# A change to a kernel

A Trainium2 kernel in raw Bass. Each change is traced through the code before it is run; then its result is given, and at the end why.

## The inputs

From the reference program:

~~~python
kernel_name = 'mk_adj_preln_d1_adj_256_38f0bc'
_drawn_inputs = setup_inputs
def setup_inputs(seed: int = 0):
    np.random.seed(seed)
    _w = jnp.asarray
    def _rec_inputs():
        import jax
        import jax.numpy as jnp
        _gk = jax.random.key(seed)
        x = -0.000929 + 1 * jax.random.normal(jax.random.fold_in(_gk, 1), (8192, 256), jnp.float32)
        _a = jax.random.bernoulli(jax.random.fold_in(_gk, 2), 0.000976562, (8192, 8192))
        _a = jnp.logical_or(_a, jnp.swapaxes(_a, -1, -2))
        _a = jnp.logical_or(_a, jnp.eye(8192, dtype=bool))
        adj = _a.astype(jnp.int32)
        return x, adj
    x, adj = _rec_inputs()
    def _L0_gnn_setup():
        import jax, jax.numpy as jnp
        import numpy as np
        HEADS = 4
        OUT_DIM = 64
        NEG_SLOPE = 0.2
        key = jax.random.key(seed)
        k1, k2, k3, k4 = jax.random.split(key, 4)
        n, in_dim = (4096, 256)
        x = jax.random.normal(k1, (n, in_dim), dtype=jnp.float32)
        adj = jax.random.randint(k2, (n, n), 0, 2, dtype=jnp.int32)
        W = jax.random.normal(k3, (in_dim, HEADS * OUT_DIM), dtype=jnp.float32) * 0.05
        att = jax.random.normal(k4, (HEADS, 2 * OUT_DIM), dtype=jnp.float32) * 0.05
        return {'x': x, 'adj': adj, 'W': W, 'att': att}
    _L0_gnn_all = _L0_gnn_setup()
    _L0_gnn_in = {k: v for k, v in _L0_gnn_all.items() if k in ('W', 'att', )}
    del _L0_gnn_all
    return {
        "x": x,
        "adj": adj,
        "L0_gnn_W": _L0_gnn_in["W"],
        "L0_gnn_att": _L0_gnn_in["att"],
    }
def setup_inputs(seed=0):
    import zlib
    import numpy as np
    out = dict(_drawn_inputs(seed))
    spreads = {}
    factors = {'L0_gnn_att': 3.781}
    for name, (base, spread) in spreads.items():
        noise = np.random.default_rng([zlib.crc32(name.encode()), seed]).standard_normal(out[name].shape)
        drawn = base * np.exp(spread * noise) if base else spread * noise
        out[name] = jnp.asarray(drawn.astype(out[name].dtype))
    for name, factor in factors.items():
        out[name] = (out[name] * factor).astype(out[name].dtype)
    return out
~~~

## The kernel

This version passes the check below. Parts that the changes do not touch are left out, as marked.

~~~python
import concourse.bass as bass
from concourse import mybir
from contextlib import ExitStack
def gat_kernel(nc: bass.Bass, x: bass.AP, adj: bass.AP, W: bass.AP, att: bass.AP, out: bass.AP):
    f32, f16, bf16 = mybir.dt.float32, mybir.dt.float16, mybir.dt.bfloat16
    f8, u8, u16, u32, i32 = (mybir.dt.float8e5, mybir.dt.uint8, mybir.dt.uint16, mybir.dt.uint32,
                             mybir.dt.int32)
    ALU, ACT, AX = mybir.AluOpType, mybir.ActivationFunctionType, mybir.AxisListType
    P = 128
    N, C = x.shape
    H = att.shape[0]
    D = att.shape[1] // 2
    KC = C // P
    WE = C + 2 * H
    PAIR = 2 * P
    NT = N // PAIR
    NR = N // P
    IT = 8
    F = IT * P
    NI = N // F
    G1 = D + 1
    GW = 2 * G1
    GP = 136
    DVE_CMP = (3, 5, 7)
    BT = 8
    NB = NT // BT
    SLOTT = 2
    NS = BT // SLOTT
    NC = 8
    NM = 4
# ... lines 31 to 36 stand in the diff
    HUGE = 2.0 ** 80
    LEAST = 2.0 ** -40
    LEAK = 0.2
    EPS = 1e-5
    BITS = 0x78787878
    SIGNS = 0x80808080
    TWOS = 0x40404040
    pack = nc.dram_tensor("pack", [H, NS * NB, P, PKB], u8).ap()
# ... lines 45 to 47 left out
    adj_t = adj.rearrange("(t p b) j -> p t b j", p=P, b=2)
    ctx = ExitStack()
    with ctx:
        def sb(name, shape, dt):
            return ctx.enter_context(nc.sbuf_tensor(name, shape, dt))
        def sem(name):
            return ctx.enter_context(nc.semaphore(name))
        adjT = sb("adjT", [P, 2, NT, 2 * F], u8)
        raw = sb("raw", [P, 2, IT, PAIR], i32)
        nat = sb("nat", [P, 2, IT, PAIR], u8)
        wslot = sb("wslot", [P, NS, PKB], u8)
        plus = sb("plus", [P, NC, 2 * F], u8)
        minus = sb("minus", [P, NM, 2 * F], u8)
        srep = sb("srep", [P, 2, F], f32)
        bias = sb("bias", [P, H, NR], f32)
        hbias = sb("hbias", [P, 2, NR], f32)
        accs = sb("accs", [P, 2 * IT, GW], f32)
# ... lines 65 to 67 left out
        coef = sb("coef", [P, NI * H + 1, IT, 2], f32)
        ident = sb("ident", [P, P], f32)
        identb = sb("identb", [P, P], bf16)
        oneb = sb("oneb", [P, GW], bf16)
        small = sb("small", [P, 32], f32)
        hsb = adjT[:, 1, :, :].rearrange("p t f -> p (t f)").bitcast(f32).rearrange(
            "p (r c) -> p r c", c=C)
        scr = plus[:, :, :].rearrange("p a b -> p (a b)").bitcast(f32)
        hn = scr[:, 0:2 * C].rearrange("p (b c) -> p b c", b=2)
        hnT = scr[:, 2 * C:4 * C].rearrange("p (b c) -> p b c", b=2)
        attb = scr[:, 1024:1536]
        wtmp = scr[:, 1536:2048]
        wsq = scr[:, 2048:2560].rearrange("p (k c) -> p k c", k=KC)
        ones = scr[:, 2560:2688]
        sTs = scr[:, 2688:3200]
        x32 = scr.rearrange("p (s m r g) -> p s m r g", s=NPB, m=2, g=D)
        osc = minus[:, :, :].rearrange("p a b -> p (a b)").bitcast(f32)
        wext = osc[:, 0:KC * WE].rearrange("p (k c) -> p k c", k=KC)
        meta = osc[:, KC * WE:KC * WE + H * 16 * METAW].rearrange("p (h s w) -> p h s w", h=H, w=METAW)
        stats = osc[:, 1168:1168 + 6 * NR].rearrange("p (r s) -> p r s", s=6)
        mean, var, nmr, tmp, std, rstd = (osc[:, 1552 + NR * k:1552 + NR * (k + 1)] for k in range(6))
        asc = accs[:, :, :].rearrange("p a b -> p (a b)")
        sd = asc[:, 0:2 * H * NR].rearrange("p (k r) -> p k r", k=2 * H)
        vv = asc[:, 512:1024].rearrange("p (m h r) -> p m h r", m=2, h=H)
        gg = asc[:, 1024:1536].rearrange("p (m h r) -> p m h r", m=2, h=H)
        pw = asc[:, 1536:1792]
        pat = asc[:, 1792:1856]
        pat_b = pat.bitcast(f8)
# ... lines 96 to 103 stand in the diff
        tp = ctx.enter_context(nc.psum_tensor("tp", [P, 2, F], bf16))
        def group(m, r):
            return acc[:, 3 * m + r // 3, (r % 3) * GP:(r % 3) * GP + GW]
        def rows_in(bank):
            return range(3 * (bank % 3), min(3 * (bank % 3) + 3, IT))
        w_ld, att_ld = sem("w_ld"), sem("att_ld")
        x_ld = [sem(f"x_ld{k}") for k in range(4)]
        raw_ld = [sem(f"raw_ld{k}") for k in range(2)]
        const_rdy, wext_rdy = sem("const_rdy"), sem("wext_rdy")
        norm_rdy, nmax_rdy, nsq_rdy = sem("norm_rdy"), sem("nmax_rdy"), sem("nsq_rdy")
        stats_rdy, var_rdy, std_rdy, rstd_rdy = sem("stats_rdy"), sem("var_rdy"), sem("std_rdy"), sem("rstd_rdy")
        hn_rdy = sem("hn_rdy")
        hT_ps = sem("hT_ps")
        hT_rdy = sem("hT_rdy")
        h_ps = sem("h_ps")
        h_rdy = sem("h_rdy")
        sd_rdy = sem("sd_rdy")
        nat_rdy = sem("nat_rdy")
        tp_rdy = sem("tp_rdy")
        adjT_rdy = sem("adjT_rdy")
# ... lines 124 to 133 left out
        pk_st = [sem(f"pk_st{k}") for k in range(NPB)]
# ... lines 135 to 147 left out
        def weights_of(s, m):
            return packs[s][:, :, 0:XB].bitcast(f16).rearrange("p k (r m g) -> p k r m g", m=2, g=GP)[:, :, :, m, :]
        def lows(s):
            return acc[:, 2 * (s % 2):2 * (s % 2) + 2, 0:CT * D]
        block = ctx.enter_context(nc.Block())
        def hold(eng, s, v):
            eng.wait_ge(s, v)
            eng.sem_inc(gate, 1)
        def chunk(c4, s):
            return c4 // (NCH // NPB), (c4 % (NCH // NPB)) * (2 * NPB) + 2 * s
        def blocks(eng, body):
            with eng.Fori(0, NI - 1) as ib:
                body(ib, True)
            body(NI - 1, False)
        def heads(eng, ib, at_head, at_body):
            with eng.Fori(0, H // 2) as hp:
                for odd in range(2):
# ... lines 165 to 167 left out
                    with eng.Fori(1, NB) as tb:
                        at_body(odd, g, tb, False)
        @block.sync
        def _(sp):
            sp.dma_start(wext[:, :, 0:C], W.rearrange("(k p) n -> p k n", p=P)).then_inc(w_ld, 16)
            sp.dma_start(attb, att.rearrange("h d -> (h d)").partition_broadcast(P)).then_inc(att_ld, 16)
            for k in range(4):
# ... lines 175 to 190 stand in the diff
            sp.wait_ge(sT_st, 16)
            sp.dma_start(srep[:, 0, :], srow[0, 0:F].partition_broadcast(P)).then_inc(s_ld[0], 16)
            with sp.Fori(0, H * NCH // NPB) as c4:
                for s in range(NPB):
                    hold(sp, hi_rdy, c4 * (2 * NPB) + (2 * s + 10))
                    hold(sp, lo_rdy, c4 * NPB + (s + 5))
                    hold(sp, lom_rdy, c4 * NPB + (s + 3))
                    hold(sp, meta_cp, c4 * (3 * NPB) + (3 * s + 3))
# ... lines 199 to 212 stand in the diff
                    hold(sp, steps, g * NT + NC)
                    sp.dma_start(srep[:, 1 - odd, :],
                                 srow[nxt % H, bass.ds((nxt // H) * F, F)].partition_broadcast(P)
                                 ).then_inc(s_ld[1 - odd], 16)
                def at_body(odd, g, tb, first):
                    n = g * NB + tb
                    def more(s):
                        if prep:
                            hold(sp, nat_rdy, n * 2 + (NT + s + 3))
                            hold(sp, plus_rdy, n * BT + 1)
                            m2 = n + NT // 2
                            sp.dma_start_transpose(
                                adjT[:, (m2 // (NT // 2)) % 2, (m2 % (NT // 2)) * 2 + s, :].bitcast(u16).rearrange(
                                    "p (i r) -> p i r", i=IT),
                                nat[:, s, :, :].rearrange("p i j -> p (i j)").bitcast(u16)).then_inc(turned[s], 16)
                            load_raw((n + (NT // 2 + 1)) % (NI * NT // 2), s)
                    def refill(s):
                        nxt = n + 1
                        hold(sp, steps, n * BT + (SLOTT * (s + 1) + NC))
                        sp.dma_start(wslot[:, s, :], pack[(nxt // NB) % H, (nxt % NB) * NS + s, :, :]
                                     ).then_inc(w_slot[s], 16)
                    more(0)
                    refill(0)
                    refill(1)
                    more(1)
                    refill(2)
                    refill(3)
                heads(sp, ib, at_head, at_body)
            blocks(sp, body)
# ... lines 242 to 248 stand in the diff
        def _(pool):
            pool.memset(ident[:, :], 0.0).then_inc(pseq, 1)
            pool.memset(identb[:, :], 0.0).then_inc(pseq, 1)
            pool.memset(ones, 1.0).then_inc(const_rdy, 1)
            pool.memset(wslot[:, :, :].rearrange("p s b -> p (s b)").bitcast(u32), 0).then_inc(const_rdy, 1)
            pool.memset(oneb[:, :], 1.0).then_inc(const_rdy, 1)
            pool.memset(coef[:, 0, :, :], 1.0).then_inc(const_rdy, 1)
            pool.wait_ge(pseq, 2)
            pool.affine_select(out=ident[:, :], in_=ident[:, :], compare_op=ALU.not_equal, fill=1.0, base=0,
                               pattern=[[-1, P]], channel_multiplier=1).then_inc(const_rdy, 1)
            pool.affine_select(out=identb[:, :], in_=identb[:, :], compare_op=ALU.not_equal, fill=1.0, base=0,
                               pattern=[[-1, P]], channel_multiplier=1).then_inc(const_rdy, 1)
            pool.wait_ge(dmax_rdy, 1)
            pool.partition_all_reduce(dmax, cmax, P, bass.bass_isa.ReduceOp.max).then_inc(D_rdy, 1)
            pool.wait_ge(bias_rdy, 1)
# ... lines 264 to 269 stand in the diff
                    hold(pool, pk_st[s], c4 * 16 + 16)
                    pool.tensor_copy(packs[s][:, :, XB:PKB].bitcast(u32),
                                     meta[:, h, bass.ds(first_slot, 2), :].bitcast(u32)).then_inc(meta_cp, 1)
                    for part in range(2):
                        pool.tensor_copy(
                            packs[s][:, :, 0:XB].bitcast(f16).rearrange(
                                "p k (r m g) -> p k r m g", m=2, g=GP)[:, :, :, :, part * G1 + D],
                            den[part][:, :, h, bass.ds(first_slot * (2 * SLOTT), 2 * CT)].rearrange(
                                "p m (k r) -> p k r m", k=2)).then_inc(meta_cp, 1)
            pool.wait_ge(meta_cp, 3 * H * NCH)
            pool.wait_ge(coef_rdy, 2)
            def rows_of(t, g, b):
                return t[:, bass.ds((g // H) * (IT // 2), IT // 2), b, bass.ds((g % H) * D, D)]
# ... lines 283 to 288 left out
            def head_bias(g, buf):
                pool.tensor_copy(hbias[:, buf, :], bias[:, g % H, :]).then_inc(hb_rdy[buf], 1)
# ... lines 291 to 293 left out
            pool.sem_inc(x_ok[0], 1)
# ... lines 295 to 297 left out
            pool.sem_inc(x_ok[1], 1)
            with pool.Fori(0, NI * H // 2 - 1) as gp:
                for buf in range(2):
                    g = gp * 2 + buf
                    hold(pool, fin, g + 2)
                    head_bias(g + 2, buf)
                    store_out(g, buf)
                    hold(pool, o_st, g * 32 + 32)
                    load_x(g + 2, buf)
                    hold(pool, x_in, g * 32 + 96)
                    pool.sem_inc(x_ok[buf], 1)
            for g in range(NI * H - 2, NI * H):
                pool.wait_ge(fin, g + 2)
                store_out(g, g % 2)
# ... lines 312 to 338 stand in the diff
                act.activation(vv[:, 1, h, :], sd[:, H + h, :], ACT.Exp, bias=neg2d[:, h:h + 1],
                               scale=LEAK).then_inc(v_rdy, 1)
# ... lines 341 to 346 stand in the diff
                    act.wait_ge(x32_rdy, c4 * NPB + (s + 1))
                    for m in (1, 0):
                        act.activation(weights_of(s, m)[:, :, :, 0:D],
                                       x32[:, s, m, :, :].rearrange("p (k r) g -> p k r g", k=2),
                                       ACT.Copy).then_inc(hi_rdy, 1)
                    act.wait_ge(lo_ps, c4 * NPB + (s + 5))
# ... lines 353 to 358 stand in the diff
                    hold(act, hb_rdy[odd], g // 2 + 1)
                def at_body(odd, g, tb, first):
                    n = g * NB + tb
                    for tt in range(BT):
                        r = 2 * (tb * BT + tt)
                        hold(act, steps, n * BT + (tt + 1))
                        cm = plus[:, tt % NC, :].rearrange("p (f b) -> p f b", b=2)
                        for b in range(2):
                            if b == 0 or tt not in DVE_CMP:
                                ins = act.activation(cm[:, :, b].bitcast(mybir.dt.int8), srep[:, odd, :],
                                                     ACT.Identity, bias=hbias[:, odd, r + b:r + b + 1],
                                                     scale=HUGE)
                        ins.then_inc(cmp_act, 1)
                        if first and tt == 4:
                            sums_out(g)
                with act.Fori(0, H // 2) as hp:
# ... lines 375 to 379 left out
            def sums_out(g):
                act.wait_ge(num_rdy, g + 1)
                for k in range(6):
                    if k < 5:
                        act.wait_ge(bank_done, g * (5 * NB) + (k + 1))
                    else:
                        act.wait_ge(steps, g * NT + NC)
                    first_row = IT * (k // 3) + rows_in(k)[0]
                    m = len(rows_in(k))
                    act.activation(accs[:, first_row:first_row + m, :],
                                   acc[:, k, 0:m * GP].rearrange("p (a g) -> p a g", a=m)[:, :, 0:GW],
                                   ACT.Copy).then_inc(out_rdy, 1)
            act.wait_ge(zero_done, 1)
            act.wait_ge(lo_rdy, H * NCH + NPB)
            act.wait_ge(meta_cp, 3 * H * NCH)
            blocks(act, body)
            sums_out(NI * H)
        @block.vector
        def _(dve):
            own = [0]
            def link(ins):
                own[0] += 1
                ins.then_inc(dseq, 1)
                dve.wait_ge(dseq, own[0])
            dve.memset(eps, EPS)
            dve.wait_ge(w_ld, 16)
            dve.wait_ge(att_ld, 16)
            wt4 = wtmp.rearrange("p (h s d) -> p h s d", h=H, s=2)
            at4 = attb.rearrange("p (h s d) -> p h s d", h=H, s=2)
            for k in range(KC):
                wk = wext[:, k, 0:C].rearrange("p (h d) -> p h d", h=H)
                link(dve.tensor_tensor(wt4, wk.unsqueeze(2).broadcast_to([P, H, 2, D]), at4, ALU.mult))
                ins = dve.tensor_reduce(wext[:, k, C:WE].rearrange("p (s h) -> p h s", s=2), wt4, AX.X, ALU.add)
# ... lines 413 to 477 stand in the diff
                              ALU.logical_shift_right, ALU.logical_shift_left).then_inc(sT_rdy, 1)
            dve.tensor_scalar(ident[:, :], ident[:, :], -1.0, None, ALU.mult).then_inc(nident_rdy, 1)
            dve.wait_ge(nsq_rdy, 1)
            link(dve.tensor_scalar(cg, wnorm, 1.0, None, ALU.max))
            link(dve.reciprocal(cg, cg))
            dve.wait_ge(D_rdy, 1)
            dve.tensor_scalar(negd, dmax, -1.0, None, ALU.mult).then_inc(nD_rdy, 1)
            dve.tensor_scalar(neg2d, dmax, -LEAK, None, ALU.mult).then_inc(nD_rdy, 1)
            cf = coef[:, 1:, :, :]
            for h in range(H):
                ins = dve.tensor_scalar(cf[:, h::H, :, 0], sd[:, h, :].rearrange("p (i r) -> p i r", r=IT),
                                        dmax[:, h:h + 1], 1.0 - LEAK, ALU.add, ALU.mult)
            link(ins)
            dve.tensor_scalar(cf[:, :, :, 1], cf[:, :, :, 0], -1.0, 0.0, ALU.mult, ALU.min).then_inc(ex_rdy, 1)
# ... lines 492 to 495 left out
            link(dve.tensor_scalar(pat_b, v0, 2.0 ** -28, 2.0 ** 15, ALU.max, ALU.mult, saturate=False))
            link(dve.tensor_scalar(pat.bitcast(u32), pat.bitcast(u32), BITS, None, ALU.bitwise_and))
            link(dve.tensor_copy(pw, pat_b))
            link(dve.reciprocal(pw, pw))
            for h in range(H):
                dve.tensor_scalar(gg[:, 0, h, :], vv[:, 0, h, :], cg[:, h:h + 1], 2.0 ** 28, ALU.mult, ALU.mult)
                ins = dve.tensor_scalar(gg[:, 1, h, :], vv[:, 1, h, :], cg[:, h:h + 1], 2.0 ** 15,
                                        ALU.mult, ALU.mult)
            link(ins)
            g0 = gg[:, 0, :, :].rearrange("p h r -> p (h r)")
            link(dve.tensor_tensor(g0, g0, pw, ALU.mult))
            hs = meta.rearrange("p h s w -> p (h s) w")
            dd = sd[:, H:2 * H, :].rearrange("p h (s w) -> p (h s) w", w=2 * SLOTT)
            mag = vv[:, 0, :, :].rearrange("p h (s w) -> p (h s) w", w=2 * SLOTT)
            sgn = pw.rearrange("p (s w) -> p s w", w=2 * SLOTT)
            dve.tensor_scalar(sgn.bitcast(u32), dd.bitcast(u32), 31, 31, ALU.logical_shift_right,
                              ALU.logical_shift_left)
            link(dve.tensor_scalar(mag.bitcast(u32), dd.bitcast(u32), 0x7FFFFFFF, None, ALU.bitwise_and))
            link(dve.tensor_scalar(mag, mag, LEAST, None, ALU.max))
            link(dve.scalar_tensor_tensor(out=mag.bitcast(u32), in0=mag.bitcast(u32), scalar=1,
                                          in1=sgn.bitcast(u32), op0=ALU.bitwise_or, op1=ALU.bitwise_or))
            link(dve.tensor_scalar(pat.bitcast(u32), pat.bitcast(u32), SIGNS, None, ALU.bitwise_or))
            dd = mag
            w4 = 2 * SLOTT
            dve.tensor_scalar(bias[:, :, :].rearrange("p h (s w) -> p (h s) w", w=w4), dd, HUGE, None,
                              ALU.mult).then_inc(bias_rdy, 1)
            dve.tensor_scalar(hs[:, :, 0:w4], dd, -1.0, None, ALU.mult)
            link(dve.tensor_copy(hs[:, :, w4:METAW].bitcast(u16).rearrange("p s (k c) -> p s k c", c=2),
                                 pat.bitcast(u16).rearrange("p (s k) -> p s k", k=SLOTT).unsqueeze(3)
                                 .broadcast_to([P, H * NS * NB, SLOTT, 2])))
            gg1 = gg.rearrange("p m h r -> p (m h r)")
            den1 = [t.rearrange("p m h r -> p (m h r)") for t in den]
            link(dve.tensor_copy(den1[0], gg1))
            link(dve.tensor_tensor(den1[1], gg1, den1[0], ALU.subtract))
# ... lines 530 to 537 stand in the diff
                dve.wait_ge(hi_rdy, c4 * (2 * NPB) + (2 * s + 2))
                dve.wait_ge(lo_rdy, c4 * NPB + (s + 1))
                dve.wait_ge(lo_ps, c4 * NPB + (s + 1))
                r = first_slot * (2 * SLOTT)
                dve.tensor_tensor(
                    x32[:, s, :, :, :],
                    hsb[:, bass.ds(r, 2 * CT), bass.ds(h * D, D)].unsqueeze(1)
                    .broadcast_to([P, 2, 2 * CT, D]),
                    gg[:, :, h, bass.ds(r, 2 * CT)].unsqueeze(3).broadcast_to([P, 2, 2 * CT, D]),
                    ALU.mult).then_inc(x32_rdy, 1)
            def low_parts(c4, s):
                dve.wait_ge(x32_rdy, c4 * NPB + (s + 1))
                dve.wait_ge(hi_rdy, c4 * (2 * NPB) + (2 * s + 10))
                parts = weights_of(s, 0)
                dve.tensor_tensor(parts[:, :, :, G1:G1 + D],
                                  x32[:, s, 0, :, :].rearrange("p (k r) g -> p k r g", k=2),
                                  parts[:, :, :, 0:D], ALU.subtract).then_inc(lo_rdy, 1)
            def pack_four(c4, last):
                for s in range(NPB):
                    if s < 2:
                        scaled_rows(c4, s + 2)
# ... lines 559 to 564 stand in the diff
                pack_four(c4, False)
            pack_four(H * NCH // NPB - 1, True)
            def body(ib, prep):
                def at_body(odd, g, tb, first):
                    n = g * NB + tb
                    def compare(tt):
# ... lines 571 to 574 left out
                        dve.tensor_scalar(plus[:, tt % NC, :].rearrange("p (f b) -> p f b", b=2)[:, :, 1],
                                          srep[:, odd, :], wslot[:, s, XB:PKB].bitcast(f32)[:, j:j + 1],
                                          float(0x7F), ALU.is_le, ALU.add).then_inc(cmp_dve, 1)
                    def plus_mask(tt):
# ... lines 579 to 585 left out
                        if tt == BT - 1:
                            dve.wait_ge(turned[1], ib * (NT // 2 * 16) + 32)
                        masked = plus[:, tt % NC, :].bitcast(u32)
                        dve.scalar_tensor_tensor(out=masked, in0=masked,
                                                 scalar=wslot[:, s, XB:PKB].bitcast(u32)[:, j:j + 1],
                                                 in1=adjT[:, ib % 2, tb * BT + tt, :].bitcast(u32),
# ... lines 592 to 618 left out
                def at_head(g, odd):
                    hold(dve, s_ld[odd], (g // 2) * 16 + 16)
                    hold(dve, turned[0], ib * (NT // 2 * 16) + 16)
                    hold(dve, turned[1], ib * (NT // 2 * 16) + 16)
                heads(dve, ib, at_head, at_body)
            pm = accs[:, :, 0:G1].rearrange("p (m r) g -> p r m g", m=2)
            def epilogue(g, odd, step):
                if step == 0:
                    dve.wait_ge(out_rdy, g * 6 + 6)
                    dve.tensor_tensor(accs[:, :, 0:G1], accs[:, :, 0:G1], accs[:, :, G1:GW],
                                      ALU.add).then_inc(added, 1)
                if step == 1:
                    dve.wait_ge(added, g + 1)
                    mp = accs[:, :, 0:G1].rearrange("p (m r) g -> p m r g", m=2)
                    dve.tensor_tensor(mp, mp, coef[:, g, :, :].rearrange("p r m -> p m r").unsqueeze(3)
                                      .broadcast_to([P, 2, IT, G1]), ALU.mult).then_inc(scaled, 1)
                if step == 2:
                    dve.wait_ge(scaled, g + 1)
                    dve.tensor_tensor(pm[:, :, 0, :], pm[:, :, 0, :], pm[:, :, 1, :], ALU.add).then_inc(joined, 1)
                if step == 3:
                    dve.wait_ge(joined, g + 1)
                    dve.reciprocal(rden[:, :], pm[:, :, 0, D]).then_inc(rden_rdy, 1)
                if step == 4:
                    dve.wait_ge(rden_rdy, g + 1)
                    dve.tensor_tensor(num[:, :, :], pm[:, :, 0, 0:D],
                                      rden[:, :].unsqueeze(2).broadcast_to([P, IT, D]),
                                      ALU.mult).then_inc(num_rdy, 1)
                if step == 5:
                    dve.wait_ge(num_rdy, g + 2)
                    dve.wait_ge(x_ok[1 - odd], g // 2 + 1)
# ... lines 649 to 654 stand in the diff
        @block.tensor
        def _(pe):
# ... lines 657 to 664 stand in the diff
            pe.sem_inc(lom_rdy, 2)
            pe.sem_inc(num_rdy, 1)
            for s in pk_st:
                pe.sem_inc(s, 16)
            for s in range(2):
                pe.sem_inc(turned[s], 16 * (s + 1))
            pe.wait_ge(const_rdy, 6)
            pe.wait_ge(wext_rdy, KC + 1)
# ... lines 673 to 683 stand in the diff
                pe.wait_ge(hT_rdy, r + 1)
# ... lines 685 to 715 stand in the diff
                    pe.wait_ge(lom_rdy, c4 * NPB + (s + 1))
                    for k in range(2):
                        pe.matmul(lows(s)[:, k, :],
                                  ident[:, :], x32[:, s, 1, CT * k:CT * (k + 1), :].rearrange("p r g -> p (r g)"),
                                  start=True, stop=False, skip_group_check=True)
                    pe.wait_ge(hi_rdy, c4 * (2 * NPB) + (2 * s + 9))
                    for k in range(2):
                        ins = pe.matmul(lows(s)[:, k, :].rearrange("p (r g) -> p r g", g=D), identb[:, :],
# ... lines 724 to 729 stand in the diff
                    ins = pe.matmul(group(bank // 3, r), identb[:, :], oneb[:, :], start=(r % 3 == 0), stop=False,
                                    skip_group_check=True)
                if bank < 5:
                    ins.then_inc(bank_done, 1)
            ins.then_inc(zero_done, 1)
            def body(g, tb, first):
                n = g * NB + tb
                for tt in range(BT):
                    s, k = tt // SLOTT, tt % SLOTT
                    masks = plus[:, tt % NC, :], minus[:, tt % NM, :]
                    hold(pe, plus_rdy, n * BT + (tt + 1))
                    if k == 0:
                        hold(pe, w_slot[s], n * 16 + 16)
                    wts = wslot[:, s, 0:XB].bitcast(f16).rearrange("p (r m g) -> p r m g", m=2, g=GP)
                    for bank in range(6):
                        if bank == 3:
                            hold(pe, masks_rdy, n * BT + (tt + 1))
                        if first and tt == 0:
                            hold(pe, out_rdy, g * 6 + (bank + 1))
                        for b in range(2):
                            for i in rows_in(bank):
                                m = bank // 3
                                mk = masks[m].rearrange("p (f b) -> p f b", b=2)
                                rows = mk[:, i * P:(i + 1) * P, b].bitcast(f8)
                                ins = pe.matmul(group(m, i), rows, wts[:, 2 * k + b, m, 0:GW],
                                                start=first and tt == 0 and b == 0 and i == rows_in(bank)[0],
                                                stop=False, skip_group_check=True)
                        if tt == BT - 1 and bank < 5:
                            ins.then_inc(bank_done, 1)
                    ins.then_inc(steps, 1)
# ... lines 760 to 781 left out
~~~

## The check

Each version is built for the chip and then run in the instruction-level simulator with its race detector on. The run must end, and the outputs must be finite and agree with the reference within bounds. A version can fail by a data race, a semaphore race, a deadlock, NaN or inf, wrong values, a read of memory that it has not written, or a refusal by the build. The simulator fills memory that was never written with NaN and refuses most reads of bytes that still belong to an earlier tile. The race detector takes semaphore waits and drains, with what follows from them, as order. Queue order serves between TensorE's matmuls and transposes, except in the row-tile case below; on another engine it does not order a compute instruction's write after an earlier compute instruction's read, whatever the distance. It also counts as data races, when nothing orders them, two engines on one PSUM bank and 32-partition quadrant, reads included; two matmuls from different row tiles of one tiling mode into one bank and quadrant; and two Pool instructions in which different Q7 cores both read or both write the same 16 partitions, the cores being counted from each operand's start partition. A wait on an engine's compute instruction covers its earlier compute instructions. Most reads of SBUF or PSUM bytes last written under another tensor's name are refused, padding included.

## Change 1, to the kernel above

~~~diff
--- before.py
+++ after.py
@@ -31,6 +31,9 @@
     XB = SLOTT * 2 * 2 * GP * 2
     METAW = SLOTT * 3
     NPB = 4
+    QR = 16
+    EARLY = 24
+    LAG = 10
     PKB = XB + 4 * METAW
     CT = 4
     NCH = NT // CT
@@ -96,8 +99,10 @@
         den = [w.bitcast(f16).rearrange("p (m h r) -> p m h r", m=2, h=H) for w in (asc[:, 768:1024], pw)]
         rawb = raw[:, :, :, :].rearrange("p s i j -> p (s i j)").bitcast(u8)
         packs = [wslot[:, 0:2, :], wslot[:, 2:4, :]] + [
-            rawb[:, 2 * PKB * k:2 * PKB * (k + 1)].rearrange("p (k b) -> p k b", k=2) for k in range(2)]
-        assert NPB == len(packs)
+            bytes_.rearrange("p (k b) -> p k b", k=2) for bytes_ in (
+                rawb[:, IT * PAIR * 4:IT * PAIR * 4 + 2 * PKB],
+                minus[:, :, :].rearrange("p a b -> p (a b)")[:, 912 * 4:912 * 4 + 2 * PKB])]
+        assert NPB == len(packs) and KC * WE + H * 16 * METAW <= 912
         cmax, dmax, negd, neg2d, cg, wn2, wnorm = (small[:, 4 * k:4 * k + 4] for k in range(7))
         eps = small[:, 28:29]
         acc = ctx.enter_context(nc.psum_tensor("acc", [P, 6, 512], f32))
@@ -175,16 +180,20 @@
                 r = NR // 4
                 sp.dma_start(hsb[:, r * k:r * k + r, :].rearrange("p (t b) c -> p t b c", b=2),
                              x_t[:, r // 2 * k:r // 2 * (k + 1), :, :]).then_inc(x_ld[k], 16)
-            def load_raw(m2, s):
+            def load_tile(j, s):
                 for b in range(2):
                     sp.dma_start(raw[:, s, :, :].rearrange("p (t b) j -> p t b j", b=2)[:, :, b, :],
-                                 adj_t[:, bass.ds((m2 // (NT // 2)) * (IT // 2), IT // 2), b,
-                                       bass.ds((m2 % (NT // 2)) * (2 * PAIR) + s * PAIR, PAIR)]
+                                 adj_t[:, bass.ds((j // NT) * (IT // 2), IT // 2), b,
+                                       bass.ds((j % NT) * PAIR, PAIR)]
                                  ).then_inc(raw_ld[s], 16)
-            with sp.Fori(0, NT // 2) as m2:
+            def load_raw(m2, s):
+                load_tile(m2 * 2 + s, s)
+            with sp.Fori(0, EARLY // 2) as m2:
                 for s in range(2):
                     sp.wait_ge(nat_rdy, m2 * 2 + (s + 1))
                     load_raw(m2, s)
+            sp.wait_ge(nat_rdy, EARLY + 1)
+            load_tile(EARLY, 0)
             sp.wait_ge(sT_rdy, 1)
             sp.dma_start(srow.rearrange("h (r q) -> r h q", q=P),
                          sTs[0:NR, :].rearrange("r (h q) -> r h q", h=H)).then_inc(sT_st, 16)
@@ -199,14 +208,15 @@
                     h, first_slot = chunk(c4, s)
                     sp.dma_start(pack[h, bass.ds(first_slot, 2), :, :].rearrange("k p b -> p k b"),
                                  packs[s]).then_inc(pk_st[s], 16)
+                    if s == 1:
+                        hold(sp, nat_rdy, c4 + (EARLY + 3))
+                        load_tile(c4 + (EARLY + 1), 0)
             for s in range(2):
                 sp.wait_ge(pk_st[s], 16 * (H * NCH // NPB + 1))
             for s in range(NS):
                 sp.dma_start(wslot[:, s, :], pack[0, s, :, :]).then_inc(w_slot[s], 16)
-            for s in range(2, NPB):
-                sp.wait_ge(pk_st[s], 16 * (H * NCH // NPB + 1))
-            for s in range(2):
-                load_raw(NT // 2, s)
+            sp.wait_ge(pk_st[2], 16 * (H * NCH // NPB + 1))
+            load_raw(NT // 2, 1)
             def body(ib, prep):
                 def at_head(g, odd):
                     nxt = (g + 1) % (NI * H)
@@ -242,7 +252,7 @@
             for s in range(NS):
                 sp.wait_ge(w_slot[s], 16 * (NI * H * NB + 1))
             for s in range(2):
-                sp.wait_ge(raw_ld[s], 32 * (NI * NT // 2 + 1))
+                sp.wait_ge(raw_ld[s], 32 * (NI * NT // 2 + 1 + (EARLY - NT // 2) // 2 * (1 - 2 * s)))
                 sp.wait_ge(turned[s], 16 * ((NI - 1) * NT // 2 + 1 + s))
             sp.wait_ge(s_ld[0], 16 * (NI * H // 2 + 1))
         @block.gpsimd
@@ -264,6 +274,7 @@
             for buf in range(2):
                 pool.tensor_copy(hbias[:, buf, :], bias[:, buf, :]).then_inc(hb_rdy[buf], 1)
             pool.wait_ge(g_rdy, 1)
+            pool.wait_ge(nat_rdy, EARLY + 2)
             with pool.Fori(0, H * NCH // NPB) as c4:
                 for s in range(NPB):
                     h, first_slot = chunk(c4, s)
@@ -312,27 +323,41 @@
             pool.wait_ge(o_st, NI * H * 32)
         @block.scalar
         def _(act):
+            def deviations(k):
+                act.wait_ge(var_rdy, k + 1)
+                rows = slice(QR * k, QR * (k + 1))
+                act.activation(std[:, rows], var[:, rows], ACT.Sqrt).then_inc(std_rdy, 1)
+            def normalise(r):
+                if r % QR == 0:
+                    act.wait_ge(rstd_rdy, r // QR + 1)
+                act.wait_ge(hT_ps, r + 1)
+                act.activation(hn[:, r % 2, :], hsb[:, r, :], ACT.Relu, bias=nmr[:, r:r + 1],
+                               scale=rstd[:, r:r + 1]).then_inc(hn_rdy, 1)
+            def store_h(r):
+                act.wait_ge(h_ps, r + 3)
+                act.activation(hsb[:, r, :], acc[:, 2 + r % 4, 0:C], ACT.Copy).then_inc(h_rdy, 1)
+            def store_T(j):
+                act.wait_ge(tp_rdy, j + 3)
+                act.activation(adjT[:, 0, j, :].bitcast(bf16), tp[:, j % 2, :], ACT.Copy).then_inc(adjT_rdy, 1)
+            deviations(0)
+            for r in range(2):
+                normalise(r)
+            for t in range(NT):
+                if t % (QR // 2) == 6 and t < NT - QR // 2:
+                    deviations(t // (QR // 2) + 1)
+                for b in range(2):
+                    if t < NT - 1:
+                        normalise(2 * t + 2 + b)
+                    store_h(2 * t + b)
+                bank = 2 + 2 * (t % 2)
+                act.activation(sd[:, :, 2 * t:2 * t + 2], acc[:, bank:bank + 2, C:WE].rearrange("p b k -> p k b"),
+                               ACT.Copy).then_inc(sd_rdy, 1)
+                if t >= LAG:
+                    store_T(t - LAG)
             act.wait_ge(nmax_rdy, 1)
             act.activation(wnorm, wn2, ACT.Sqrt, scale=float(C)).then_inc(nsq_rdy, 1)
-            act.wait_ge(var_rdy, 1)
-            act.activation(std, var, ACT.Sqrt).then_inc(std_rdy, 1)
-            act.wait_ge(rstd_rdy, 1)
-            def normalise(r, b):
-                hold(act, hT_ps, r + 1)
-                act.activation(hn[:, b, :], hsb[:, r, :], ACT.Relu, bias=nmr[:, bass.ds(r, 1)],
-                               scale=rstd[:, bass.ds(r, 1)]).then_inc(hn_rdy, 1)
-            def store_h(r, b):
-                hold(act, h_ps, r + 3)
-                act.activation(hsb[:, r, :], acc[:, 2 + b, 0:C], ACT.Copy).then_inc(h_rdy, 1)
-                act.activation(sd[:, :, r], acc[:, 2 + b, C:WE], ACT.Copy).then_inc(sd_rdy, 1)
-            for b in range(2):
-                normalise(b, b)
-            with act.Fori(0, NT - 1) as t:
-                for b in range(2):
-                    normalise(t * 2 + (2 + b), b)
-                    store_h(t * 2 + b, b)
-            for b in range(2):
-                store_h(NR - 2 + b, b)
+            for j in range(NT - LAG, EARLY - 1):
+                store_T(j)
             act.wait_ge(nD_rdy, 2)
             for h in range(H):
                 act.activation(vv[:, 0, h, :], sd[:, H + h, :], ACT.Exp, bias=negd[:, h:h + 1]).then_inc(v_rdy, 1)
@@ -341,6 +366,7 @@
             act.wait_ge(ex_rdy, 2)
             cf = coef[:, 1:, :, :].rearrange("p g r m -> p (g r m)")
             act.activation(cf, cf, ACT.Exp).then_inc(coef_rdy, 1)
+            store_T(EARLY - 1)
             with act.Fori(0, H * NCH // NPB) as c4:
                 for s in range(NPB):
                     act.wait_ge(pk_st[s], c4 * 16 + 16)
@@ -353,6 +379,10 @@
                     act.activation(weights_of(s, 1)[:, :, :, G1:G1 + D],
                                    lows(s).rearrange("p k (r g) -> p k r g", g=D),
                                    ACT.Copy, scale=-1.0).then_inc(lom_rdy, 1)
+                    if s == NPB - 1:
+                        act.wait_ge(tp_rdy, c4 + (EARLY + 3))
+                        act.activation(adjT[:, 0, c4 + EARLY, :].bitcast(bf16), tp[:, 0, :],
+                                       ACT.Copy).then_inc(adjT_rdy, 1)
             def body(ib, prep):
                 def at_head(g, odd):
                     hold(act, s_ld[odd], (g // 2) * 16 + 16)
@@ -413,65 +443,77 @@
                 ins.then_inc(wext_rdy, 1)
                 dve.wait_ge(wext_rdy, k + 1)
             dve.tensor_tensor(wsq, wext[:, :, 0:C], wext[:, :, 0:C], ALU.mult).then_inc(wext_rdy, 1)
+            def row_stats(r):
+                dve.bn_stats(stats[:, r, :], hsb[:, r, :]).then_inc(stats_rdy, 1)
+            def variances(k):
+                dve.wait_ge(stats_rdy, QR * (k + 1))
+                rows = slice(QR * k, QR * (k + 1))
+                me, ve, mo, vo = (stats[:, rows, c] for c in (1, 2, 4, 5))
+                mn, v, t = mean[:, rows], var[:, rows], tmp[:, rows]
+                dve.tensor_tensor(mn, me, mo, ALU.add)
+                link(dve.tensor_tensor(t, me, mo, ALU.subtract))
+                link(dve.tensor_tensor(t, t, t, ALU.mult))
+                link(dve.tensor_tensor(v, ve, vo, ALU.add))
+                link(dve.scalar_tensor_tensor(out=v, in0=t, scalar=C / 4.0, in1=v, op0=ALU.mult, op1=ALU.add))
+                dve.tensor_scalar(v, v, 1.0 / C, EPS, ALU.mult, ALU.add).then_inc(var_rdy, 1)
+            def reciprocals(k):
+                dve.wait_ge(var_rdy, k + 1)
+                dve.wait_ge(std_rdy, k + 1)
+                rows = slice(QR * k, QR * (k + 1))
+                mn, v, t, q = mean[:, rows], var[:, rows], tmp[:, rows], rstd[:, rows]
+                link(dve.reciprocal(q, std[:, rows]))
+                link(dve.tensor_tensor(t, q, q, ALU.mult))
+                link(dve.tensor_tensor(t, t, v, ALU.mult))
+                link(dve.tensor_scalar(t, t, -0.5, 1.5, ALU.mult, ALU.add))
+                link(dve.tensor_tensor(q, q, t, ALU.mult))
+                dve.scalar_tensor_tensor(out=nmr[:, rows], in0=mn, scalar=-0.5, in1=q, op0=ALU.mult,
+                                         op1=ALU.mult).then_inc(rstd_rdy, 1)
+            dve.wait_ge(x_ld[0], 16)
+            for r in range(QR):
+                row_stats(r)
+            variances(0)
+            reciprocals(0)
             dve.wait_ge(norm_rdy, 1)
             dve.tensor_reduce(wn2, acc[:, 5, 0:C].rearrange("p (h d) -> p h d", h=H), AX.X,
                               ALU.max).then_inc(nmax_rdy, 1)
-            for k in range(4):
-                dve.wait_ge(x_ld[k], 16)
-                with dve.Fori(0, NR // 16) as r4:
-                    for u in range(4):
-                        r = r4 * 4 + (NR // 4 * k + u)
-                        dve.bn_stats(stats[:, r, :], hsb[:, r, :]).then_inc(stats_rdy, 1)
-            dve.wait_ge(stats_rdy, NR)
-            me, ve, mo, vo = (stats[:, :, c] for c in (1, 2, 4, 5))
-            dve.tensor_tensor(mean, me, mo, ALU.add)
-            link(dve.tensor_tensor(tmp, me, mo, ALU.subtract))
-            link(dve.tensor_tensor(tmp, tmp, tmp, ALU.mult))
-            link(dve.tensor_tensor(var, ve, vo, ALU.add))
-            link(dve.scalar_tensor_tensor(out=var, in0=tmp, scalar=C / 4.0, in1=var, op0=ALU.mult, op1=ALU.add))
-            dve.tensor_scalar(var, var, 1.0 / C, EPS, ALU.mult, ALU.add).then_inc(var_rdy, 1)
-            dve.wait_ge(var_rdy, 1)
-            dve.wait_ge(std_rdy, 1)
-            link(dve.reciprocal(rstd, std))
-            link(dve.tensor_tensor(tmp, rstd, rstd, ALU.mult))
-            link(dve.tensor_tensor(tmp, tmp, var, ALU.mult))
-            link(dve.tensor_scalar(tmp, tmp, -0.5, 1.5, ALU.mult, ALU.add))
-            link(dve.tensor_tensor(rstd, rstd, tmp, ALU.mult))
-            dve.scalar_tensor_tensor(out=nmr, in0=mean, scalar=-0.5, in1=rstd, op0=ALU.mult,
-                                     op1=ALU.mult).then_inc(rstd_rdy, 1)
-            def convert(m2, s):
-                dve.wait_ge(raw_ld[s], m2 * 32 + 32)
-                dve.wait_ge(tp_rdy, m2 * 2 + (s + 1))
-                dve.tensor_scalar(nat[:, s, :, :], raw[:, s, :, :], 0.0, float(0x7C), ALU.is_gt,
+            def convert(j, s, half):
+                if half == 0:
+                    dve.wait_ge(raw_ld[s], (j // 2 + 1) * 32)
+                    dve.wait_ge(tp_rdy, j + 1)
+                rows = slice(half * IT // 2, (half + 1) * IT // 2)
+                ins = dve.tensor_scalar(nat[:, s, rows, :], raw[:, s, rows, :], 0.0, float(0xF8), ALU.is_gt, ALU.mult)
+                if half == 1:
+                    ins.then_inc(nat_rdy, 1)
+            def convert_late(c4):
+                dve.wait_ge(raw_ld[0], c4 * 32 + (EARLY // 2 + 1) * 32)
+                dve.wait_ge(tp_rdy, c4 + (EARLY + 2))
+                dve.tensor_scalar(nat[:, 0, :, :], raw[:, 0, :, :], 0.0, float(0xF8), ALU.is_gt,
                                   ALU.mult).then_inc(nat_rdy, 1)
             def convert_next(n, s):
-                dve.wait_ge(raw_ld[s], n * 32 + (NT // 2 + 1) * 32)
+                dve.wait_ge(raw_ld[s], n * 32 + (NT // 2 + 1 + (EARLY - NT // 2) // 2 * (1 - 2 * s)) * 32)
                 dve.wait_ge(turned[s], n * 16 + 16 * (s + 1))
                 dve.tensor_scalar(nat[:, s, :, :], raw[:, s, :, :], 0.0, float(0xF8), ALU.is_gt,
                                   ALU.mult).then_inc(nat_rdy, 1)
-            def store_T(m2, s):
-                dve.wait_ge(tp_rdy, m2 * 2 + (s + 3))
-                dve.tensor_scalar(adjT[:, (m2 // (NT // 2)) % 2, (m2 % (NT // 2)) * 2 + s, :].bitcast(u16),
-                                  tp[:, s, :].bitcast(u16), 1, None,
-                                  ALU.logical_shift_left).then_inc(adjT_rdy, 1)
             def copy_hT(r, b):
                 dve.wait_ge(hT_ps, r + 3)
                 dve.wait_ge(h_ps, r + 1)
                 dve.tensor_copy(hnT[:, b, :], acc[:, b, 0:C]).then_inc(hT_rdy, 1)
-            def project(t2, last):
-                for u in range(2):
-                    r = t2 * 4 + 2 * u
-                    copy_hT(r + 1, 1)
-                    convert(t2, u)
-                    if not (last and u == 1):
-                        copy_hT(r + 2, 0)
-                        store_T(t2, u)
-            copy_hT(0, 0)
-            with dve.Fori(0, NT // 2 - 1) as t2:
-                project(t2, False)
-            project(NT // 2 - 1, True)
-            store_T(NT // 2 - 1, 1)
-            dve.wait_ge(sd_rdy, NR + 2)
+            for t in range(NT):
+                k, u = t // (QR // 2) + 1, t % (QR // 2)
+                more = list(range(QR * k + 3 * u, QR * k + min(3 * u + 3, QR))) if k < NR // QR else []
+                if more and u == 0:
+                    dve.wait_ge(x_ld[k], 16)
+                for b in range(2):
+                    copy_hT(2 * t + b, b)
+                    if t >= LAG - 1:
+                        convert(t - LAG + 1, (t - LAG + 1) % 2, b)
+                    for r in more[b::2]:
+                        row_stats(r)
+                if k < NR // QR and u == 5:
+                    variances(k)
+                if k < NR // QR and u == 6:
+                    reciprocals(k)
+            dve.wait_ge(sd_rdy, NT + 2)
             dve.tensor_reduce(cmax, sd[:, H:2 * H, :], AX.X, ALU.max).then_inc(dmax_rdy, 1)
             dve.wait_ge(sT_ps, 1)
             dve.tensor_scalar(sTs[0:NR, :].bitcast(u32), acc[0:NR, 4, 0:H * P].bitcast(u32), 1, 1,
@@ -530,8 +572,10 @@
             dve.wait_ge(coef_rdy, 1)
             dve.tensor_scalar(cf[:, :, :, 0], cf[:, :, :, 0], 2.0 ** -12, None, ALU.mult).then_inc(coef_rdy, 1)
             dve.nop().then_inc(g_rdy, 1)
-            dve.wait_ge(h_rdy, NR + 2)
+            dve.wait_ge(h_rdy, NR + 4)
             dve.wait_ge(const_rdy, 6)
+            for half in range(2):
+                convert(EARLY - 1, 1, half)
             dve.wait_ge(sT_st, 16)
             def scaled_rows(c4, s):
                 h, first_slot = chunk(c4, s)
@@ -559,6 +603,8 @@
                     elif not last:
                         scaled_rows(c4 + 1, s - 2)
                     low_parts(c4, s)
+                    if s == 1:
+                        convert_late(c4)
             scaled_rows(0, 0)
             scaled_rows(0, 1)
             with dve.Fori(0, H * NCH // NPB - 1) as c4:
@@ -649,6 +695,7 @@
                     head = osb[:, 1 - odd, :, :]
                     dve.tensor_tensor(head, head, num[:, :, :], ALU.add).then_inc(fin, 1)
             dve.wait_ge(adjT_rdy, NT + 2)
+            dve.wait_ge(pk_st[3], 16 * (H * NCH // NPB + 1))
             blocks(dve, body)
             for step in range(6):
                 epilogue(NI * H, 0, step)
@@ -657,8 +704,9 @@
             for s in (hT_ps, h_ps, tp_rdy):
                 pe.sem_inc(s, 2)
             pe.sem_inc(steps, NC)
-            for s in (hT_rdy, h_rdy, sd_rdy, nat_rdy, adjT_rdy):
+            for s in (hT_rdy, sd_rdy, nat_rdy, adjT_rdy):
                 pe.sem_inc(s, 2)
+            pe.sem_inc(h_rdy, 4)
             pe.sem_inc(hi_rdy, 2 * NPB)
             for s in (lo_rdy, lo_ps):
                 pe.sem_inc(s, NPB)
@@ -673,11 +721,11 @@
             for k in range(KC):
                 ins = pe.matmul(acc[:, 5, 0:C], ones, wsq[:, k, :], start=(k == 0), stop=(k == KC - 1))
             ins.then_inc(norm_rdy, 1)
-            def transpose_adj(m2, s):
-                pe.wait_ge(nat_rdy, m2 * 2 + (s + 3))
-                pe.wait_ge(adjT_rdy, m2 * 2 + (s + 1))
+            def transpose_adj(j, slot, bank):
+                pe.wait_ge(nat_rdy, j + 3)
+                pe.wait_ge(adjT_rdy, j + 1)
                 for i in range(IT):
-                    ins = pe.transpose(tp[:, s, i * P:(i + 1) * P], nat[:, s, i, :].bitcast(bf16), identb[:, :])
+                    ins = pe.transpose(tp[:, bank, i * P:(i + 1) * P], nat[:, slot, i, :].bitcast(bf16), identb[:, :])
                 ins.then_inc(tp_rdy, 1)
             def transpose_row(r, b):
                 pe.wait_ge(hn_rdy, r + 1)
@@ -685,31 +733,38 @@
                 for k in range(KC):
                     ins = pe.transpose(acc[:, b, k * P:(k + 1) * P], hn[:, b, k * P:(k + 1) * P], ident[:, :])
                 ins.then_inc(hT_ps, 1)
-            def project(t2, last):
+            def project(t2, u, adjacency, last=False):
+                r = t2 * 4 + 2 * u
+                for b in range(2):
+                    if not (last and b == 1):
+                        transpose_row(r + (b + 1), 1 - b)
+                    pe.wait_ge(hT_rdy, r + (b + 3))
+                    pe.wait_ge(h_rdy, r + (b + 1))
+                    pe.wait_ge(sd_rdy, t2 * 2 + (u + 1))
+                    for k in range(KC):
+                        ins = pe.matmul(acc[:, 2 + 2 * u + b, 0:WE], hnT[:, b, k * P:(k + 1) * P], wext[:, k, :],
+                                        start=(k == 0), stop=(k == KC - 1))
+                    ins.then_inc(h_ps, 1)
+                    if b == 0 and adjacency:
+                        transpose_adj(t2 * 2 + (u - LAG), u, u)
+            pe.wait_ge(nmax_rdy, 1)
+            transpose_row(0, 0)
+            with pe.Fori(0, LAG // 2) as t2:
                 for u in range(2):
-                    r = t2 * 4 + 2 * u
-                    for b in range(2):
-                        if not (last and u == 1 and b == 1):
-                            transpose_row(r + (b + 1), 1 - b)
-                        pe.wait_ge(hT_rdy, r + (b + 3))
-                        pe.wait_ge(h_rdy, r + (b + 1))
-                        pe.wait_ge(sd_rdy, r + (b + 1))
-                        for k in range(KC):
-                            ins = pe.matmul(acc[:, 2 + b, 0:WE], hnT[:, b, k * P:(k + 1) * P], wext[:, k, :],
-                                            start=(k == 0), stop=(k == KC - 1))
-                        ins.then_inc(h_ps, 1)
-                        if b == 0:
-                            transpose_adj(t2, u)
-            transpose_row(0, 0)
-            with pe.Fori(0, NT // 2 - 1) as t2:
-                project(t2, False)
-            project(NT // 2 - 1, True)
-            pe.wait_ge(sd_rdy, NR + 2)
-            pe.wait_ge(h_rdy, NR + 2)
+                    project(t2, u, False)
+            with pe.Fori(LAG // 2, NT // 2 - 1) as t2:
+                for u in range(2):
+                    project(t2, u, True)
+            for u in range(2):
+                project(NT // 2 - 1, u, True, u == 1)
+            transpose_adj(NT - LAG, 0, 0)
+            pe.wait_ge(sd_rdy, NT + 2)
+            pe.wait_ge(h_rdy, NR + 4)
             for h in range(H):
                 ins = pe.transpose(acc[0:NR, 4, h * P:(h + 1) * P], sd[:, h, :], ident[:, :])
             ins.then_inc(sT_ps, 1)
             pe.wait_ge(nident_rdy, 1)
+            transpose_adj(EARLY - 1, 1, 1)
             with pe.Fori(0, H * NCH // NPB) as c4:
                 for s in range(NPB):
                     pe.wait_ge(x32_rdy, c4 * NPB + (s + 1))
@@ -724,6 +779,8 @@
                                         weights_of(s, 1)[:, k, :, 0:D], start=False, stop=True,
                                         skip_group_check=True)
                     ins.then_inc(lo_ps, 1)
+                    if s == NPB - 2:
+                        transpose_adj(c4 + EARLY, 0, 0)
             pe.wait_ge(lom_rdy, H * NCH + 2)
             for bank in range(6):
                 for r in rows_in(bank):
~~~

### Trace

1. The diff, in order.
- Constants QR=16, EARLY=24, LAG=10.
- `packs[2]` moves to raw slot 1, `packs[3]` to `minus` from byte 3648.
- SP: tiles 0..24 load early, 25..32 inside the pack loop; waits on pk_st[3] go, final raw_ld counts shift.
- Pool: extra nat_rdy wait.
- ACT: statistics in quarters, sd per pair, tp evacuated by ACT, late stores.
- DVE: quartered statistics, half converts with 0xF8, convert_late, a pk_st[3] wait.
- PE: h_rdy starts at 4, four projection banks, lagged transposes, late ones in tp bank 0.

2. Sizes: N=8192, C=256, NT=32, NR=64, XB=2176, PKB=2200. Raw slot 1 is bytes 8192..16383 and the pack takes 4400. In `minus`, 3648+4400=8048 of 8192. KC*WE+H*16*METAW = 528+384 = 912, so the assert holds and meta is not overlapped.

3. Do values survive the ACT copy as bf16? The pair patterns are 0, 0x00F8, 0xF800 and 0xF8F8. 0x00F8 has exponent field 1, so it is normal; the others are finite. ACT may read bf16 in PSUM, and the destination is SBUF. No shift is needed, since convert_next also uses 0xF8. This closes.

4. Statistics quarters. `row_stats` covers 0..15, then for k=1 three rows per u, the last being row 31 at u=5; `variances(1)` follows at t=5. ACT calls `deviations(1)` at t=6, DVE `reciprocals(1)` at the end of t=6, and ACT needs it at normalise(16), t=7. At t=5 DVE needs T(11), whose normalise ran at ACT t=4, so no cycle. The last quarter, k=3, is finished at t=22 for row 48 at t=23.

5. Projection banks. `acc[:, 2 + 2 * u + b` equals 2+r%4, as in `store_h`. `h_rdy` from 4: row r waits r+1, hence r-3 stores, rows through r-4. `sd_rdy` from 2: pair t waits t+1, hence t-1 copies, through t-2. Both free the bank. Order is T(r+1), M(r); ACT issues N(r+2) before S(r), and N(r+2) needs T(r). No deadlock. Bank 5's norm is guarded by `pe.wait_ge(nmax_rdy, 1)`.

6. Adjacency, early. DVE converts j at t=j+9, PE transposes at t=j+10, ACT stores at that t's end. Trip j=2: PE waits nat_rdy 5 (three converts) and adjT_rdy 3 (one store, j=0), freeing bank 0. Convert(j) waits tp_rdy j+1, hence transpose j-2. Tile 22 is transposed after the loop; tile 23 is converted by DVE after coef_rdy, transposed after nident_rdy, and stored by ACT after its coef_rdy. None of these waits on a later one.

7. Late bank: every tile 24+c4 uses tp bank 0, yet PE waits `adjT_rdy, j + 1`. For j=25 that is 26, meaning stores 0..23, not 24. Can tile 25 overwrite tile 24 unread? At c4=1, s=2 PE has already waited hi_rdy 8+4+9=21, which is 13 real increments after the initial 8. ACT's 13th hi comes in c4=1, s=2, after its store of tile 24 at the end of c4=0. That covers it, on every trip alike. The nat slot: convert_late(1) waits tp_rdy 27, hence transpose 24. Closed.

8. Raw counts. Slot 0 receives 12 loads, then 24, then 25..32: 21. Slot 1 receives 12 plus one: 13. `convert_next` at n=0 waits (17+4)*32 and (17-4)*32, which matches. SP reloads slot 0 at c4 on nat_rdy c4+27, i.e. tile c4+24 converted. convert_late(0) needs 13*32, the load of tile 24. Closed.

9. Reuse of pack slots. Pool waits nat_rdy 26, i.e. convert(23), so raw slot 1 is free; DVE's earlier h_rdy wait also covers ACT's reads of nmr and rstd. ACT enters through x32_rdy, which follows the same DVE work. DVE writes `minus` masks only after `dve.wait_ge(pk_st[3], 144)`. SP no longer waits on pk_st[3], but refills hold real `steps`, which follow DVE masks made after that wait.

10. Who writes every byte that the `packs[3]` store reads? `sp.dma_start(pack[...], packs[s])` reads all 2200 bytes of both halves. Each weight row has GP=136 f16 columns, but the writers fill 0:D, column D, G1:G1+D and column G1+D: columns 0..129. Columns 130..135, 12 bytes per row, have no pack writer.
- `packs[0]`, `packs[1]`: padding is zeroed by `pool.memset(wslot...)`.
- `packs[2]`: padding holds adjacency data loaded under `raw`.
- `packs[3]`: byte 3648 is word 912. The first padding is bytes 3908..3919, words 977..979. In `minus`, wext and meta end at word 912, stats begin at 1168, and rstd ends at 1936.

11. Does another line fill words 912..1167 first? const_rdy's six producers are ones, wslot, oneb, coef and two selects; none is `minus`. Mask writes to `minus` come in the body, after the stores. The printed osc views leave the gap empty, and words 1936..2011 as well. DVE lines 492–495 are left out; the printed ones give them no reason to write there. PE later reads only `0:GW`, so those bytes would not alter a result, but the store itself reads unwritten bytes, on the first trip (c4=0, s=3), on every schedule. The bytes are u8, so no NaN need show as a number; the fault is the unwritten read.

12. Ordering and counts close, the late tp bank through `hi_rdy`. What remains is the padding in `packs[3]`: the old place was filled by the adjacency load, the new one is not. It would be met at the first store from that buffer, before any output. The forecast is a refused read of unwritten memory, with some doubt whether a byte copy of unused padding is caught.

Verdict before the run: it reads memory that it has not written, or goes out of bounds (chance of passing: 40 in 100).

### Result

The version read memory that it had not written, or went out of bounds.

~~~text
RuntimeError: Attempt to read data for sbuf tensor minus (id: 11) accessed memory that's partially uninitialized
~~~

## Trying a fix

Steps 10 and 11 found this fault: the message's tensor minus holds packs[3], and its store reads words 912..2011. Words 912..1167 and 1936..2011 include padding that nobody fills. One repair writes both gaps before that store; DVE can, ahead of its lo_rdy signal.

~~~diff
--- before.py
+++ after.py
@@ -433,4 +433,6 @@
                 dve.wait_ge(dseq, own[0])
             dve.memset(eps, EPS)
+            dve.memset(osc[:, 912:1168], 0.0)
+            dve.memset(osc[:, 1936:2012], 0.0)
             dve.wait_ge(w_ld, 16)
             dve.wait_ge(att_ld, 16)
~~~

Both gaps get zeros under the name minus; stats and the six vectors write words 1168..1935 between them. SP waits lo_rdy from DVE before the store, so the memsets are ordered ahead. They overlap neither wext, meta nor a statistics write and change no semaphore count or space total. The remaining risk is a second fault in the lagged transposes or moved packs that the early stop hid; their counts close in the trace, so a pass is likely. Chance of passing: 84 in 100.

The patched version passed the check.

The pass confirms that zeros in the two gaps end the refusal; with both memsets in one run, neither is proven alone, and the patched version was not run on a chip. PE reads only `0:GW`, so results stay as before: the patch quiets the check over unused padding. It gives up no part of the change and adds no wait, only two DVE memsets. One DVE memset over words 912 to 2011, ahead of `row_stats`, could serve too, but would overlap the statistics' words.

## Why change 1 failed

The deciding rule, no read of unwritten memory, is the checker's, and it holds for a DMA's byte copy of padding too. Before the change the adjacency loads had filled this pack's place in `raw`, and the `wslot` memset covers `packs[0]` and `packs[1]`. By the code PE takes `0:GW` and DVE takes `XB:PKB`, so the padding feeds no result: only the checker objects, and the memsets only give unused bytes a value (chip not run).

The trace in hindsight. The forecast was right, by the real cause. Step 10 decided it, and step 11 ruled out other printed writers; it rested partly on left-out DVE lines, and the result bears it out. The result also settles step 12's doubt: a byte copy of unused padding is caught. The patched version's pass bears out the orders argued in steps 4 to 9, since those lines stand in it unchanged. Step 7's cover through `hi_rdy` is among them. No second fault was named.

To carry over. When a staging buffer moves to another tensor and a DMA copies it whole, list the padding its writers skip and find who wrote those bytes at the new address; the old place may have been filled by unrelated loads.
